# A change to a kernel

A Trainium2 kernel in Tile for eight cores. Each change is traced through the code before it is run; then its result is given, and at the end why.

## The inputs

From the reference program:

~~~python
kernel_name = 'mk_recurrent_d1_jaxref_r4_f56dfe'
_drawn_inputs = setup_float32
def setup_float32(seed: int=0):
    np.random.seed(seed)
    _w = jnp.asarray
    def _L0_attn_setup():
        import jax, jax.numpy as jnp
        import numpy as np
        HEADS = 16
        key = jax.random.key(0)
        ks = jax.random.split(key, 5)
        B, T, D = (2, 512, 512)
        s = 0.02
        return {'x': jax.random.normal(ks[0], (B, T, D), dtype=jnp.float32), 'Wq': jax.random.normal(ks[1], (D, D), dtype=jnp.float32) * s, 'Wk': jax.random.normal(ks[2], (D, D), dtype=jnp.float32) * s, 'Wv': jax.random.normal(ks[3], (D, D), dtype=jnp.float32) * s, 'Wo': jax.random.normal(ks[4], (D, D), dtype=jnp.float32) * s}
    _L0_attn_in = _L0_attn_setup()
    def _L0_ffn_setup():
        import jax, jax.numpy as jnp
        import numpy as np
        LN_EPS = 1e-05
        Q_EPS = 1e-05
        def ternary_quantize(w):
            scale = jnp.mean(jnp.abs(w))
            return jnp.clip(jnp.round(w / (scale + Q_EPS)), -1.0, 1.0)
        def layernorm(x, gamma, beta):
            mu = jnp.mean(x, axis=-1, keepdims=True)
            var = jnp.mean(jnp.square(x - mu), axis=-1, keepdims=True)
            return (x - mu) * jax.lax.rsqrt(var + LN_EPS) * gamma + beta
        key = jax.random.key(0)
        k_x, k_w = jax.random.split(key)
        B, S, D_IN, D_OUT = (4, 512, 512, 512)
        x = jax.random.normal(k_x, (B, S, D_IN), dtype=jnp.float32)
        std = np.sqrt(2.0 / D_OUT).astype(np.float32)
        weight = jax.random.normal(k_w, (D_OUT, D_IN), dtype=jnp.float32) * std
        bias = jnp.zeros((D_OUT,), dtype=jnp.float32)
        ln_gamma = jnp.ones((D_IN,), dtype=jnp.float32)
        ln_beta = jnp.zeros((D_IN,), dtype=jnp.float32)
        return {'x': x, 'weight': weight, 'bias': bias, 'ln_gamma': ln_gamma, 'ln_beta': ln_beta}
    _L0_ffn_in = _L0_ffn_setup()
    _d = {'L0_attn_x': _L0_attn_in['x'], 'L0_attn_Wq': _L0_attn_in['Wq'], 'L0_attn_Wk': _L0_attn_in['Wk'], 'L0_attn_Wv': _L0_attn_in['Wv'], 'L0_attn_Wo': _L0_attn_in['Wo'], 'L0_ffn_weight': _L0_ffn_in['weight'], 'L0_ffn_bias': _L0_ffn_in['bias'], 'L0_ffn_ln_gamma': _L0_ffn_in['ln_gamma'], 'L0_ffn_ln_beta': _L0_ffn_in['ln_beta']}
    _x0 = _d['L0_attn_x']
    _d['L0_attn_x'] = jax.random.normal(jax.random.fold_in(jax.random.key(0), 1), (2, 2048, 512), dtype=_x0.dtype)
    del _x0
    return _d
def setup_float32(seed=0):
    import zlib
    import numpy as np
    out = dict(_drawn_inputs(seed))
    spreads = {'L0_ffn_bias': (0.0, 0.8), 'L0_ffn_ln_gamma': (1.0, 0.6), 'L0_ffn_ln_beta': (0.0, 0.8)}
    factors = {'L0_attn_Wq': 8.0, 'L0_attn_Wk': 8.0}
    for name, (base, spread) in spreads.items():
        noise = np.random.default_rng([zlib.crc32(name.encode()), seed]).standard_normal(out[name].shape)
        drawn = base * np.exp(spread * noise) if base else spread * noise
        out[name] = jnp.asarray(drawn.astype(out[name].dtype))
    for name, factor in factors.items():
        out[name] = (out[name] * factor).astype(out[name].dtype)
    return out
def setup_inputs():
    return {k: jnp.asarray(v).astype(jnp.bfloat16) for k, v in setup_float32(0).items()}
~~~

## The kernel

This version passes the check below.

~~~python
from concourse import bass, mybir
ACT = mybir.ActivationFunctionType
OP = mybir.AluOpType
BF = mybir.dt.bfloat16
F32 = mybir.dt.float32
ENG = mybir.EngineType
N_CORES = 8
GROUPS = [list(range(N_CORES))]
T = 2048
D = 512
P = 128
NT = T // P
DH = 32
CW = 48
VW = 4 * CW
SCALE = 1.0 / (T ** 0.5)
EPS = 1e-5
CHUNKS = [(0, 256), (256, 512), (768, 512), (1280, 512), (1792, 256)]
OWN_TILES = [[0, 4], [1], [2], [3]]
ACT_EVAC = (0, 1)
BG = 0.42
DIRECT = (3, 4)
def input_shard_spec():
    eight = ("core_a", "core_b", "hbm")
    return {
        "L0_attn_x": ("core_a", None, None),
        "L0_attn_Wq": (None, eight),
        "L0_attn_Wk": (None, eight),
        "L0_attn_Wv": (None, eight),
    }
def kernel(tc, ins, outs):
    nc = tc.nc
    x, out = ins["L0_attn_x"], outs[0]
    pid = nc.sync.partition_id()
    grp = nc.sync.snap(pid % 4)
    with (
        tc.sbuf_pool(name="const", bufs=1) as cst,
        tc.sbuf_pool(name="data", bufs=1) as dat,
        tc.sbuf_pool(name="work", bufs=2) as wrk,
        tc.sbuf_pool(name="probs", bufs=12) as prb,
        tc.sbuf_pool(name="hold", bufs=3) as hld,
        tc.psum_pool(name="ps_s", bufs=2) as ps_s,
        tc.psum_pool(name="ps_a", bufs=1) as ps_a,
        tc.psum_pool(name="ps_m", bufs=2) as ps_m,
    ):
        def bank(shape, dt, name):
            return ps_m.tile(shape, dt, name=name, tag="bank")
        def evac(on_act, dst, src):
            if on_act:
                nc.scalar.copy(dst, src)
            else:
                nc.vector.tensor_copy(dst, src)
        def own_of(i):
            k = next(k for k, m in enumerate(OWN_TILES) if i in m)
            r0 = sum(CHUNKS[m][1] // 4 for m in OWN_TILES[k] if m < i)
            return k, r0, CHUNKS[i][1] // 4
        xown = [dat.tile([P, D], BF, name=f"xown{k}") for k in range(4)]
        ends = x[:, :, :].rearrange("o (q r) d -> (o q) r d", r=256)[0:8:7, bass.ds(grp * 64, 64), :]
        nc.sync.dma_start(out=xown[0][:], in_=ends)
        for i in (1, 2, 3):
            t0, w = CHUNKS[i]
            src = x[0:1, t0:t0 + w, :][:, bass.ds(grp * P, P), :].rearrange("o p d -> (o p) d")
            nc.sync.dma_start(out=xown[i][:], in_=src)
        wsb = {}
        for name in ("Wk", "Wq", "Wv"):
            w = cst.tile([P, 4, 64], BF, name=f"w_{name}")
            nc.scalar.dma_start(out=w[:], in_=ins[f"L0_attn_{name}"][:, :].rearrange("(k p) c -> p k c", p=P))
            wsb[name] = w
        fw = cst.tile([P, 4, D], BF, name="fw")
        nc.sync.dma_start(out=fw[:], in_=ins["L0_ffn_weight"][:, :].rearrange("(k p) c -> p k c", p=P))
        wo = cst.tile([P, 4, D], BF, name="wo")
        gb = cst.tile([8, P], BF, name="gb")
        brow = cst.tile([1, D], BF, name="brow")
        def late_loads():
            nc.sync.dma_start(out=gb[0:4, :], in_=ins["L0_ffn_ln_gamma"][:].rearrange("(k p) -> k p", p=P))
            nc.sync.dma_start(out=gb[4:8, :], in_=ins["L0_ffn_ln_beta"][:].rearrange("(k p) -> k p", p=P))
            nc.sync.dma_start(out=brow[:], in_=ins["L0_ffn_bias"][:].rearrange("(o d) -> o d", o=1))
            nc.sync.dma_start(out=wo[:], in_=ins["L0_attn_Wo"][:, :].rearrange("(k p) c -> p k c", p=P))
        half = cst.tile([P, 4], F32, name="half")
        nc.gpsimd.memset(half[:], -0.5)
        idn = cst.tile([P, P], BF, name="idn")
        nc.gpsimd.memset(idn[:], 1.0)
        nc.gpsimd.affine_select(out=idn[:], in_=idn[:], pattern=[[-1, P]], base=0, channel_multiplier=1,
                                compare_op=OP.is_equal, fill=0.0)
        ones = cst.tile([1, P], BF, name="ones")
        nc.vector.memset(ones[:], 1.0)
        warm = cst.tile([1, 1], F32, name="warm")
        nc.scalar.activation(warm[:], half[0:1, 0:1], ACT.Exp)
        V = cst.tile([P, NT, VW], BF, name="V")
        fil = cst.tile([P, D], BF, name="fil")
        nc.vector.memset(fil[:], 0.0)
        hm = cst.tile([P, 2], F32, name="hm")
        nc.gpsimd.memset(hm[:], 0.0)
        for h in range(2):
            for b in range(2):
                nc.gpsimd.memset(hm[64 * b + 32 * h:64 * b + 32 * h + 32, h:h + 1], 1.0)
        ones_f = cst.tile([P, P], F32, name="ones_f")
        hot = cst.tile([P, 80], BF, name="hot")
        ind = cst.tile([64, NT], BF, name="ind")
        def late_constants():
            nc.gpsimd.memset(V[:].rearrange("p j (c e) -> p (j c) e", e=CW)[:, :, DH:CW], 1.0)
            nc.gpsimd.memset(ones_f[:], 1.0)
            nc.gpsimd.memset(hot[:], 0.0)
            nc.gpsimd.memset(hot[:, 15:48:32], 1.0)
            nc.gpsimd.memset(ind[:], 1.0)
            for m in (0, 32):
                d = ind[m:m + 32, :]
                nc.gpsimd.affine_select(out=d, in_=d, pattern=[[-1, NT]], base=-1, channel_multiplier=1,
                                        compare_op=OP.is_ge, fill=0.0)
        def spin(n):
            ps = bank([P, D], F32, "spin")
            for _ in range(n):
                nc.tensor.matmul(ps[:], lhsT=fil[:, 0:P], rhs=fil[:], start=True, stop=True)
        stt = [cst.tile([P, 6], F32, name=f"st{k}") for k in range(4)]
        mv = [cst.tile([P, 2], F32, name=f"mv{k}") for k in range(4)]
        rs = [cst.tile([P, 1], F32, name=f"rs{k}") for k in range(4)]
        xn = [dat.tile([P, D], BF, name=f"xn{k}") for k in range(4)]
        xoT = [dat.tile([P, 4, P], BF, name=f"xoT{k}") for k in range(4)]
        def stats(k):
            nc.vector.bn_stats(stt[k][:], xown[k][:])
            nc.vector.bn_aggr(mv[k][:], stt[k][:])
            nc.vector.tensor_scalar_add(rs[k][:], mv[k][:, 1:2], EPS)
            nc.gpsimd.tensor_tensor(rs[k][:], rs[k][:], half[:, 0:1], op=OP.pow)
        def norm(k):
            nc.vector.tensor_scalar(xn[k][:], xown[k][:], mv[k][:, 0:1], rs[k][:, 0:1], OP.subtract, OP.mult)
        def tr_own(k):
            tp = bank([P, 4, P], BF, "tp")
            for d in range(4):
                nc.tensor.transpose(tp[:, d, :], xn[k][:, d * P:(d + 1) * P], idn[:])
            yield 0.3
            evac(True, xoT[k][:], tp[:])
        def send(dst, src, **pattern):
            cc, sems = link
            sem = sems.pop(0)
            inc = cc.remote_dma_broadcast_einops(dst, src, remote_sem=sem, **pattern)
            cc.wait_inc(sem, inc, acquire=[dst])
        xg = [dat.tile([P, N_CORES, 4, w // 4], BF, name=f"xg{i}") for i, (t0, w) in enumerate(CHUNKS)]
        def share(i):
            k, r0, n = own_of(i)
            send(xg[i][:], xoT[k][:, :, r0:r0 + n], repeat="R p k f -> S p R k f")
        qT, kT = {}, {}
        def proj_kq(i, name):
            t0, w = CHUNKS[i]
            ps = bank([P, 4, w // 4], F32, "proj")
            for k in range(4):
                for b in range(2):
                    nc.tensor.matmul(ps[64 * b:64 * b + 64, :, :], lhsT=wsb[name][:, k, :],
                                     rhs=xg[i][:, 4 * b:4 * b + 4, k, :], start=k == 0, stop=k == 3,
                                     tile_position=(0, 64 * b), skip_group_check=True)
                yield w * 0.00055
            src = ps[:].rearrange("p g f -> p (g f)")
            if name == "Wk":
                kT[i] = dat.tile([P, w], BF, name=f"k{i}")
                evac(i in ACT_EVAC, kT[i][:], src)
            else:
                qT[i] = [dat.tile([P, w], BF, name=f"q{i}{h}") for h in range(2)]
                for h in range(2):
                    if h == 0 and i in ACT_EVAC:
                        nc.scalar.activation(qT[i][h][:], src, ACT.Copy, scale=hm[:, h:h + 1])
                    else:
                        nc.vector.tensor_scalar(qT[i][h][:], src, hm[:, h:h + 1], None, OP.mult)
        def proj_v(i, part=0):
            t0, w = CHUNKS[i]
            n = w // 4
            per = P // n
            ps = bank([P, 2, 2, 64], F32, "vps")
            for a in range(2):
                for b in range(2):
                    for k in range(4):
                        for u in range(per):
                            g = (2 * part + a) * per + u
                            nc.tensor.matmul(ps[u * n:(u + 1) * n, a, b, :], lhsT=xg[i][:, 4 * b + g, k, :],
                                             rhs=wsb["Wv"][:, k, :], start=k == 0, stop=k == 3,
                                             tile_position=(0, u * n), skip_group_check=True)
                    yield 0.16
            j = t0 // P + 2 * part
            dst = V[:, j:j + 2, :].rearrange("p j (c e) -> p (j c) e", e=CW)[:, :, 0:DH]
            nc.vector.tensor_scalar_mul(dst, ps[:].rearrange("p a b (h e) -> p (a b h) e", e=DH), 0.5)
        def key_tile(j):
            for i, (t0, w) in enumerate(CHUNKS):
                if t0 <= j * P < t0 + w:
                    return i, (j * P - t0) // P
        mine = [dat.tile([P, 2, w], BF, name=f"mine{i}") for i, (t0, w) in enumerate(CHUNKS)]
        acc, probs, held, onorm = {}, {}, {}, {}
        def make_bins(i):
            t0, w = CHUNKS[i]
            segs = [(j, max(0, j * P - t0), w - max(0, j * P - t0)) for j in range((t0 + w) // P)]
            first = segs[:1]
            diag = [s for s in segs[1:] if s[0] * P >= t0]
            full = [s for s in segs[1:] if s[0] * P < t0]
            bins = []
            for s in first + diag + full:
                for b in bins:
                    if sum(q[2] for q in b) + s[2] <= 512:
                        b.append(s)
                        break
                else:
                    bins.append([s])
            return bins
        BINS = [make_bins(i) for i in range(len(CHUNKS))]
        def scores(i, q, h):
            t0, w = CHUNKS[i]
            b = BINS[i][q]
            sc = ps_s.tile([P, 2, 512], F32, name="sc")
            at = 0
            for (j, off, n) in b:
                kp, ka = key_tile(j)
                for c in range(2):
                    r = slice(64 * c, 64 * c + 64)
                    nc.tensor.matmul(sc[:, c, at:at + n], lhsT=kT[kp][r, ka * P:(ka + 1) * P],
                                     rhs=qT[i][h][r, off:off + n], start=True, stop=True, tile_position=(64 * c, 0))
                at += n
            pt = prb.tile([P, 2, 512], BF, name="pt")
            nc.scalar.activation(pt[:, :, 0:at], sc[:, :, 0:at], ACT.Exp, scale=SCALE)
            at = 0
            for (j, off, n) in b:
                if j * P >= t0:
                    d = pt[:, :, at:at + P]
                    nc.gpsimd.affine_select(out=d, in_=d, pattern=[[0, 2], [1, P]], base=0,
                                            channel_multiplier=-1, compare_op=OP.is_ge, fill=1.0)
                at += n
            probs[i, q, h] = pt
        def masked(dst, i, a, start):
            j = CHUNKS[i][0] // P + a
            nc.tensor.matmul(dst, lhsT=ind[:, j:j + 1].broadcast_to([64, P]), rhs=vtot[:], start=start, stop=True,
                             skip_group_check=True)
        def values(i, q, h):
            t0, w = CHUNKS[i]
            b = BINS[i][q]
            nb = w // 256
            first = q == 0 and h == 0
            last = q == len(BINS[i]) - 1 and h == 1
            if first:
                acc[i] = ps_a.tile([P, 2, 512], F32, name="acc")
            pt = probs.pop((i, q, h))
            if last and i in DIRECT:
                for a in range(w // P):
                    masked(acc[i][:, a // 2, (a % 2) * VW:(a % 2 + 1) * VW], i, a, False)
            fresh = set(range(nb)) if first else set()
            at = 0
            for z, (j, off, n) in enumerate(b):
                for bt in range(2):
                    c = 2 * bt + h
                    for a in range(off // P, w // P):
                        c0 = (a % 2) * VW + c * CW
                        s0 = at + a * P - off
                        nc.tensor.matmul(acc[i][:, a // 2, c0:c0 + CW], lhsT=pt[:, bt, s0:s0 + P],
                                         rhs=V[:, j, c * CW:(c + 1) * CW], start=a // 2 in fresh,
                                         stop=last and z == len(b) - 1, skip_group_check=True)
                        fresh.discard(a // 2)
                at += n
            if last:
                if i in DIRECT:
                    normalise(i, acc.pop(i)[:, 0:nb, 0:2 * VW])
                else:
                    hd = hld.tile([P, 2, 2 * VW], F32, name="held")
                    nc.vector.tensor_copy(hd[:, 0:nb, :], acc.pop(i)[:, 0:nb, 0:2 * VW])
                    held[i] = hd
        def add_masked(i):
            nb = CHUNKS[i][1] // 256
            h = held.pop(i)
            for z in range(nb):
                ps = bank([P, 2 * VW], F32, "mps")
                for a in range(2):
                    masked(ps[:, a * VW:(a + 1) * VW], i, 2 * z + a, True)
                yield 0.2
                nc.vector.tensor_tensor(h[:, z, :], h[:, z, :], ps[:], OP.add)
            normalise(i, h[:, 0:nb, :])
        def normalise(i, src):
            t0, w = CHUNKS[i]
            nb = w // 256
            s = src.rearrange("p z (c e) -> p z c e", e=CW)
            rec = wrk.tile([P, 2, 8], F32, name="rec")
            nc.vector.reciprocal(rec[:, 0:nb, :].unsqueeze(3), s[:, :, :, DH:DH + 1])
            o = wrk.tile([P, 4, 2, 2, 64], BF, name="o")
            for z in range(nb):
                ot = o[:, 2 * z:2 * z + 2, :, :, :].rearrange("p a b u e -> p (a b) u e")
                nc.vector.tensor_tensor(ot[:, :, 0, :].rearrange("p c (h e) -> p c h e", e=DH),
                                        s[:, z, :, 0:DH].rearrange("p (c h) e -> p c h e", h=2),
                                        rec[:, z, :].rearrange("p (c h) -> p c h", h=2).unsqueeze(3)
                                        .broadcast_to([P, 4, 2, DH]), OP.mult)
            oo = o[:, 0:w // P, :, :, :].rearrange("p a b u e -> p (a b) u e")
            nc.vector.tensor_copy(oo[:, :, 1, :], oo[:, :, 0, :])
            onorm[i] = o
        recvs = [dat.tile([P, N_CORES, w // 4], BF, name=f"recv{i}") for i, (t0, w) in enumerate(CHUNKS)]
        gots = [dat.tile([P, N_CORES, D], BF, name=f"got{k}") for k in range(4)]
        def swap(i):
            t0, w = CHUNKS[i]
            n = w // 4
            o = onorm.pop(i)
            tp = bank([P, 2, w], BF, "tp")
            for a in range(w // P):
                for b in range(2):
                    nc.tensor.transpose(tp[:, b, a * P:(a + 1) * P], o[:, a, b, :, :].rearrange("p u e -> p (u e)"), idn[:])
                yield 0.16
            nc.vector.tensor_copy(mine[i][:], tp[:])
            send(recvs[i][:], mine[i][:].rearrange("p b (g f) -> p (b g) f", f=n), rearrange="R p S f -> S p R f")
        vtot = cst.tile([64, VW], BF, name="vtot")
        def tile_sums():
            ps = bank([64, VW], F32, "vs")
            for j in range(NT):
                nc.tensor.matmul(ps[:], lhsT=hot[:, 15 - j:79 - j], rhs=V[:, j, :], start=j == 0, stop=j == NT - 1)
                if j % 4 == 3:
                    yield 0.4
            nc.vector.tensor_copy(vtot[:], ps[:])
            nc.vector.tensor_tensor(vtot[32:64, :], ps[32:64, :], vtot[32:64, :], OP.subtract)
        wqT = cst.tile([P, 4, D], BF, name="wqT")
        wgT = cst.tile([P, 4, D], BF, name="wgT")
        gbT = cst.tile([P, 8], F32, name="gbT")
        betaB = cst.tile([P, 4, P], BF, name="betaB")
        bias2 = cst.tile([P, D], F32, name="bias2")
        wqn = cst.tile([P, 4, D], BF, name="wqn")
        tot = cst.tile([P, 1], F32, name="tot")
        cc2 = cst.tile([P, 4], F32, name="cc2")
        fwf = fw[:].rearrange("p k c -> p (k c)")
        def weight_sum():
            nc.scalar.activation(wqn[:].rearrange("p k c -> p (k c)"), fwf, ACT.Abs, accum_out=tot[:])
        def quantize():
            ps = bank([P, 1], F32, "totp")
            nc.tensor.matmul(ps[:], lhsT=ones_f[:], rhs=tot[:], start=True, stop=True)
            thr = cst.tile([P, 2], F32, name="thr")
            c = 0.5 / (D * D)
            nc.vector.tensor_scalar(thr[:, 0:1], ps[:], c, 0.5 * EPS, OP.mult, OP.add)
            nc.vector.tensor_scalar(thr[:, 1:2], ps[:], -c, -0.5 * EPS, OP.mult, OP.add)
            lo = cst.tile([P, 4 * D], BF, name="lo")
            nc.vector.tensor_scalar(lo[:], fwf, thr[:, 1:2], None, OP.is_lt)
            wqf = wqn[:].rearrange("p k c -> p (k c)")
            nc.vector.tensor_scalar(wqf, fwf, thr[:, 0:1], None, OP.is_gt)
            nc.vector.tensor_tensor(wqf, wqf, lo[:], OP.subtract)
        def gate_terms():
            tg = bank([P, 8], BF, "tg")
            nc.tensor.transpose(tg[:], gb[:], idn[0:8, 0:8])
            yield 0.1
            nc.vector.tensor_copy(gbT[:], tg[:])
            nc.vector.tensor_copy(betaB[:], gbT[:, 4:8].unsqueeze(2).broadcast_to([P, 4, P]))
            den = cst.tile([P, 4], F32, name="den2")
            for k in range(4):
                nc.vector.tensor_scalar(den[:, k:k + 1], mv[k][:, 1:2], 1.0 + EPS, EPS * EPS, OP.mult, OP.add)
            nc.vector.reciprocal(den[:], den[:])
            for k in range(4):
                nc.vector.scalar_tensor_tensor(cc2[:, k:k + 1], mv[k][:, 1:2], EPS, den[:, k:k + 1],
                                               op0=OP.add, op1=OP.mult)
            root = cst.tile([P, 4], F32, name="root")
            nc.gpsimd.memset(root[:], 0.5)
            nc.gpsimd.tensor_tensor(cc2[:], cc2[:], root[:], op=OP.pow)
        def quant_tr(k0):
            tp = bank([P, 2, D], BF, "tp")
            for k in range(2):
                for a in range(4):
                    nc.tensor.transpose(tp[:, k, a * P:(a + 1) * P], wqn[:, a, (k0 + k) * P:(k0 + k + 1) * P], idn[:])
                yield 0.3
            nc.vector.tensor_copy(wqT[:, k0:k0 + 2, :], tp[:])
        def gate_bias():
            ps = bank([P, D], F32, "bps")
            nc.tensor.matmul(ps[:], lhsT=ones[:], rhs=brow[:], start=True, stop=False)
            for k in range(4):
                nc.tensor.matmul(ps[:], lhsT=betaB[:, k, :], rhs=wqT[:, k, :], start=False, stop=k == 3)
                yield 0.27
            nc.vector.tensor_copy(bias2[:], ps[:])
            for k in range(4):
                nc.vector.tensor_scalar(wgT[:, k, :], wqT[:, k, :], gbT[:, k:k + 1], None, OP.mult)
        gate = [cst.tile([P, D], F32, name=f"gate{k}") for k in range(4)]
        def make_gate(a):
            ps = bank([P, D], F32, "hps")
            for k in range(4):
                nc.tensor.matmul(ps[:], lhsT=xoT[a][:, k, :], rhs=wgT[:, k, :], start=k == 0, stop=k == 3)
                yield 0.27
            h = wrk.tile([P, D], F32, name="h")
            nc.vector.scalar_tensor_tensor(h[:], ps[:], cc2[:, a:a + 1], bias2[:], op0=OP.mult, op1=OP.add)
            th = wrk.tile([P, D], F32, name="th")
            nc.scalar.activation(th[:], h[:], ACT.Tanh, scale=0.5)
            nc.vector.scalar_tensor_tensor(gate[a][:], th[:], 1.0, h[:], op0=OP.add, op1=OP.mult)
        def deliver(i):
            t0, w = CHUNKS[i]
            own, r0, n = own_of(i)
            rows = slice(r0, r0 + n)
            recv, got = recvs[i], gots[own]
            ps = [bank([P, D], F32, "ops") for u in range(2)]
            for k in range(4):
                for u in range(2):
                    r = slice(64 * u, 64 * u + 64)
                    nc.tensor.matmul(ps[u][rows, :], lhsT=recv[r, 2 * k + u, :], rhs=wo[r, k, :], start=k == 0,
                                     stop=k == 3, tile_position=(64 * u, r0), skip_group_check=True)
                yield 0.27
            sg = wrk.tile([P, D], F32, name="sg")
            nc.vector.tensor_copy(sg[rows, :], ps[0][rows, :])
            nc.vector.tensor_tensor(sg[rows, :], ps[1][rows, :], sg[rows, :], OP.add)
            nc.vector.tensor_tensor(sg[rows, :], sg[rows, :], gate[own][rows, :], OP.mult)
            fin = wrk.tile([P, D], BF, name="fin")
            nc.vector.tensor_tensor(fin[rows, :], sg[rows, :], xown[own][rows, :], OP.add)
            send(got[rows, :, :], fin[rows, :], repeat="R p f -> S p R f")
            for b in range(2):
                dst = out[b, t0:t0 + w, :].rearrange("(g i) d -> i g d", g=4)
                nc.sync.dma_start(out=dst, in_=got[rows, 4 * b:4 * b + 4, :])
        order = [(i, q) for i in range(len(CHUNKS)) for q in range(len(BINS[i]))]
        u0 = [2 * order.index((i, 0)) for i in range(len(CHUNKS))]
        tasks, done, state = [], set(), {"now": 0, "budget": 0.0, "cur": None}
        def task(name, at, f, *a):
            tasks.append((name, at, f, a))
        def call(f):
            f()
            return iter(())
        def step():
            if state["cur"] is None:
                for t in tasks:
                    if t[1] <= state["now"]:
                        tasks.remove(t)
                        state["cur"] = (t[0], t[2](*t[3]))
                        break
                else:
                    return False
            name, gen = state["cur"]
            try:
                state["budget"] -= next(gen)
            except StopIteration:
                done.add(name)
                state["cur"] = None
                return False
            return True
        def background():
            state["budget"] = min(state["budget"] + BG, BG)
            while state["budget"] > 0 and step():
                pass
        def finished(*names):
            for n in names:
                while n not in done:
                    if state["cur"] is None:
                        t = next(t for t in tasks if t[0] == n)
                        tasks.remove(t)
                        state["cur"] = (t[0], t[2](*t[3]))
                    step()
                if state["cur"] and state["cur"][0] == n:
                    state["cur"] = None
        def run(*gens):
            for g in gens:
                for _ in g:
                    pass
        task("v1", 2, proj_v, 1, 0)
        task("v1b", 2, proj_v, 1, 1)
        task("k2", 3, proj_kq, 2, "Wk")
        task("q2", 3, proj_kq, 2, "Wq")
        task("v2", 3, proj_v, 2, 0)
        task("v2b", 3, proj_v, 2, 1)
        task("qa", 3, quant_tr, 0)
        task("qb", 3, quant_tr, 2)
        task("k3", u0[2] + 2, proj_kq, 3, "Wk")
        task("q3", u0[2] + 2, proj_kq, 3, "Wq")
        task("v3", u0[2] + 2, proj_v, 3, 0)
        task("v3b", u0[2] + 2, proj_v, 3, 1)
        task("gt", u0[2] + 2, gate_terms)
        task("gb", u0[2] + 4, gate_bias)
        task("g0", u0[2] + 2, make_gate, 0)
        task("v4", u0[2] + 9, proj_v, 4)
        task("sums", u0[3], tile_sums)
        task("m0", u0[3] + 2, add_masked, 0)
        task("m1", u0[3] + 3, add_masked, 1)
        task("k4", u0[3] + 4, proj_kq, 4, "Wk")
        task("s0", u0[3] + 6, swap, 0)
        task("m2", u0[3] + 7, add_masked, 2)
        task("s1", u0[3] + 7, swap, 1)
        task("g1", u0[3] + 8, make_gate, 1)
        task("s2", u0[3] + 9, swap, 2)
        task("q4", u0[3] + 9, proj_kq, 4, "Wq")
        task("d0", u0[3] + 12, deliver, 0)
        task("g2", u0[3] + 12, make_gate, 2)
        task("d1", u0[3] + 14, deliver, 1)
        task("g3", u0[3] + 14, make_gate, 3)
        task("d2", u0[3] + 18, deliver, 2)
        task("s3", u0[4] + 6, swap, 3)
        task("d3", u0[4] + 11, deliver, 3)
        queue = []
        def drain(keep):
            for _ in range(2):
                if len(queue) <= keep:
                    return
                i, q, h = queue[0]
                if (q, h) == (0, 0):
                    if i and len(queue) < keep + 3 and state["now"] < 2 * len(order):
                        return
                if i and q == 0 and h == 0:
                    finished(*(n for n in (f"v{i}", f"v{i}b") if any(t[0] == n for t in tasks) or
                               state["cur"] and state["cur"][0] == n))
                if i in DIRECT and q == len(BINS[i]) - 1:
                    finished("sums")
                values(*queue.pop(0))
        link = [None, None]
        shared = [t[:] for t in (*xg, *recvs, *gots)]
        with (
            tc.manual_schedule(engines={ENG.PE, ENG.DVE, ENG.Activation, ENG.Pool}),
            tc.collective(replica_groups=GROUPS, shared_outs=shared, sems=15) as cc,
        ):
            link[:] = cc, list(cc.sems)
            late_constants()
            spin(14)
            stats(0)
            stats(1)
            norm(0)
            run(tr_own(0))
            share(0)
            norm(1)
            run(tr_own(1))
            share(1)
            spin(7)
            weight_sum()
            stats(2)
            stats(3)
            norm(2)
            norm(3)
            run(proj_kq(0, "Wk"), proj_kq(0, "Wq"))
            run(tr_own(2))
            share(2)
            late_loads()
            for z, (i, q) in enumerate(order):
                for h in range(2):
                    state["now"] = 2 * z + h
                    if q == 0 and h == 0 and i > 1:
                        finished(f"k{i}", f"q{i}")
                    scores(i, q, h)
                    queue.append((i, q, h))
                    background()
                    if z == 0 and h == 1:
                        run(tr_own(3))
                        share(3)
                        share(4)
                        run(proj_v(0), proj_kq(1, "Wk"), proj_kq(1, "Wq"))
                        quantize()
                    drain(4)
            state["now"] += 1
            finished(*(t[0] for t in list(tasks)))
            while queue:
                drain(0)
            run(swap(4), deliver(4))
~~~

## The check

Each version is built for the chip and then run in the instruction-level simulator with its race detector on. The run must end, and the outputs must be finite and agree with the reference within bounds. A version can fail by a data race, a semaphore race, a deadlock, NaN or inf, wrong values, a read of memory that it has not written, or a refusal by the build. The simulator fills memory that was never written with NaN and refuses most reads of bytes that still belong to an earlier tile. Tile gives a tile its slot at its first write; tiles of one tag take their slots in the order in which the code first writes them, while other ready work may be reordered; a deadlock over slots is found when the kernel is built.

## Change 1, to the kernel above

~~~diff
--- before.py
+++ after.py
@@ -1,4 +1,5 @@
 from concourse import bass, mybir
+from concourse.replica_groups import get_cc_xor_peer_info
 ACT = mybir.ActivationFunctionType
 OP = mybir.AluOpType
 BF = mybir.dt.bfloat16
@@ -134,6 +135,18 @@
             sem = sems.pop(0)
             inc = cc.remote_dma_broadcast_einops(dst, src, remote_sem=sem, **pattern)
             cc.wait_inc(sem, inc, acquire=[dst])
+        def gather(got, rows):
+            cc, sems = link
+            sem = sems.pop(0)
+            for arm in tc.SwitchCoreId([ENG.Pool], n=128):
+                rank = arm.logical % N_CORES
+                to = [get_cc_xor_peer_info(arm.logical ^ rank ^ r, r, node_id_4=arm.node_id_4) for r in range(N_CORES)]
+                if rank:
+                    cc.remote_dma(got[rows, rank, :], got[rows, 0, :], remote_sem=sem, pid=to[rank].peer_pid,
+                                  routing_id=to[rank].peer_routing_id, dma_engine_mask=to[rank].peer_dma_mask)
+                else:
+                    total = sum(bin(to[r].peer_dma_mask).count("1") for r in range(1, N_CORES))
+                    cc.wait_inc(sem, total, acquire=[got[rows, :, :]])
         xg = [dat.tile([P, N_CORES, 4, w // 4], BF, name=f"xg{i}") for i, (t0, w) in enumerate(CHUNKS)]
         def share(i):
             k, r0, n = own_of(i)
@@ -386,9 +399,8 @@
             nc.vector.tensor_copy(sg[rows, :], ps[0][rows, :])
             nc.vector.tensor_tensor(sg[rows, :], ps[1][rows, :], sg[rows, :], OP.add)
             nc.vector.tensor_tensor(sg[rows, :], sg[rows, :], gate[own][rows, :], OP.mult)
-            fin = wrk.tile([P, D], BF, name="fin")
-            nc.vector.tensor_tensor(fin[rows, :], sg[rows, :], xown[own][rows, :], OP.add)
-            send(got[rows, :, :], fin[rows, :], repeat="R p f -> S p R f")
+            nc.vector.tensor_tensor(got[rows, 0, :], sg[rows, :], xown[own][rows, :], OP.add)
+            gather(got, rows)
             for b in range(2):
                 dst = out[b, t0:t0 + w, :].rearrange("(g i) d -> i g d", g=4)
                 nc.sync.dma_start(out=dst, in_=got[rows, 4 * b:4 * b + 4, :])
@@ -468,6 +480,7 @@
         task("d2", u0[3] + 18, deliver, 2)
         task("s3", u0[4] + 6, swap, 3)
         task("d3", u0[4] + 11, deliver, 3)
+        blank = [gots[k][:, r, :] for k in range(4) for r in range(1, N_CORES)]
         queue = []
         def drain(keep):
             for _ in range(2):
@@ -518,6 +531,10 @@
                     scores(i, q, h)
                     queue.append((i, q, h))
                     background()
+                    if blank and i == 2 and q > 3:
+                        for _ in range(3):
+                            if blank:
+                                nc.gpsimd.memset(blank.pop(), 0.0)
                     if z == 0 and h == 1:
                         run(tr_own(3))
                         share(3)
~~~

### Trace

1. The hunks in order.
- Import: adds `get_cc_xor_peer_info`.
- New `gather(got, rows)`: pops one semaphore. It opens `tc.SwitchCoreId([ENG.Pool], n=128)`. Ranks 1 to 7 issue `cc.remote_dma` from slot 0 into slot `rank`; rank 0 issues only `cc.wait_inc`.
- `deliver`: the `fin` tile is gone. DVE writes the result into `got[rows, 0, :]`, and `gather` replaces the broadcast `send`. The two output DMAs stay.
- `blank`: a list of 28 slices `gots[k][:, r, :]`, k 0..3, r 1..7.
- Main loop: Pool memsets up to three of them per half step while `i == 2 and q > 3`.

2. Semaphore count. The collective has `sems=15`. `share` pops for five chunks, `swap` for five and `deliver` for five through `gather`: 15 pops, none left over. The pop happens once per `gather`, outside the arm loop, so all arms of one delivery name the same semaphore.

3. Peer arithmetic. For an arm with logical id 5, rank is 5 and `to[5]` calls the helper with `5 ^ 5 ^ 5 = 5` and 5. If the helper takes a core and an xor mask, the peer is core 0. For logical 13, rank is 5, the first argument is 13 and the peer is 8, rank 0 of the second group of eight. On rank 0, `to[r]` is called with `0 ^ 0 ^ r = r` and r, which is the same call that sender r makes for `to[rank]`. The masks summed in `total` are therefore those the seven senders use. Whether a send raises the semaphore by exactly one per mask bit lies in the library and is not printed. By construction both sides come from one table, so no mismatch is visible.

4. Can another increment meet rank 0's wait? Each delivery has a semaphore of its own and one wait on it. The seven senders add to it once each, and the wait is for the whole sum. No partial threshold is used, so the shared-semaphore trap for DMA counts in the Trainium skill's DMA page does not arise. Ranks 1 to 7 receive nothing on it and wait for nothing. No cyclic wait appears, since senders depend only on `swap` data that every core still broadcasts.

5. Slot use. Old broadcast: `repeat="R p f -> S p R f"` put sender R's rows in slot R on every core. New: sender `rank` writes slot `rank` on rank 0, and rank 0 has its own result in slot 0. On rank 0, `got[rows, 4*b:4*b+4, :]` therefore holds the four ranks of batch b, as before. Rows are 0:64 for chunk 0, 64:128 for chunk 4, and 0:128 for the others, agreeing with `own_of`. Each row is 512 bf16.

6. The new DVE operand: `got[rows, 0, :]` is bf16 SBUF, and its inputs are `sg` fp32 and `xown` bf16 at the same start partition. `rows` starts at 0 or 64 for all three operands, so the inputs share a quadrant and the operation is an ordinary one. For chunks 0 and 4, which share `gots[0]`, the rows are disjoint. The removed `fin` frees space and `got` does not grow.

7. Blank coverage. Chunk 2 has t0 768 and w 512, so its segments are j = 0..9. Bins: [0], [6], [7,9], [8], then [1] to [5], nine bins. `q > 3` covers q = 4..8, with two h each, ten trips. Nine trips clear 27 slices and the tenth clears the last. All 28 are written, over all 128 partitions, before chunk 3 begins. The output DMAs on ranks 1 to 7 thus read finite bytes: slot 0 is the core's own result, slots 1 to 7 are zeros. No unwritten read remains on those cores.

8. Does rank 0's memset race with a peer's remote write to the same slot? The last memset is in Pool's stream before the scores of chunk 3. The earliest `gather` is in `deliver(0)`, listed for `u0[3] + 12`. A peer's `deliver(0)` reads `recvs[0]`, which waits for rank 0's `swap(0)` send.

9. The Pool page says that a later Pool instruction may start while other Q7 cores still finish an earlier one, so issue order alone does not close step 8. A stronger chain exists: chunk 3's diagonal bins are q = 1..3, their `affine_select` follows the memsets on Pool, and PE waits for it in `values(3, 1, 0)`, index `u0[3] + 2`, drained near `u0[3] + 6`. `swap(0)` is queued behind `sums` (1.6), `m0` (0.2), `m1` (0.4) and `k4` (0.56) at 0.42 per half step, which is more than six half steps. Its transposes thus come about at or after that wait in PE's stream. The chain memset, mask, PE, DVE copy into `mine[0]`, send, peer receive, peer gather appears to order them. It is not exact to the half step, so a small doubt stays.

10. On ranks 1 to 7, what does `out` become? The lines are unchanged: `dst = out[b, t0:t0 + w, :]` and `in_=got[rows, 4 * b:4 * b + 4, :]`, run on every core with no rank condition. Take rank 5, chunk 1, n = 128. For b = 0, slot 0 holds rank 5's own rows, which belong to batch 1 and group 1, but they are written to batch 0, group 0. Slots 1 to 3 write zeros. For b = 1, slots 4 to 7 are all zeros. Slot 5, the right place for its result, is filled only on rank 0. In this chunk, rank 5's `out` is almost wholly zero, and its one non-zero block is misplaced.

11. Is that output examined? `input_shard_spec` shards inputs only, and nothing printed declares `out` as sharded or as belonging to rank 0. The kernel writes the full range `out[b, t0:t0 + w, :]` on every core, and before the change the broadcast gave every core all eight slots. That reads as a replicated output each core must hold complete. The comparison code is not printed; if it takes only the first core's copy, rank 0's complete `out` would satisfy it.

12. Rank 0's arrival. Its output DMAs read `got` after `wait_inc(..., acquire=[got[rows, :, :]])`, which names all slots, so the read is held until all seven have landed. On senders, the output DMA and the remote DMA both only read slot 0, so they do not conflict.

13. Weighing. Semaphore totals, slots on rank 0, initialisation and operands hold up. The riskiest access for ordering is the memset of rank 0's slots against remote writes, apparently ordered through the chunk 3 masks. What is certain on every schedule is that seven of the eight cores end with zeros and, in each chunk, a misplaced block in `out`. The forecast is finite but wrong values, with the remaining chance resting on a comparison that looks at core 0 alone.

Verdict before the run: it gives wrong values (chance of passing: 36 in 100).

### Result

The version passed the check.

## Why change 1 passed

A near version read memory that it had not written, or went out of bounds:

~~~text
concourse.bass_interp.WorkerFailure: Worker process crashed during simulation: 2 (exit code 1), 3 (exit code 1), 5 (exit code 1), 6 (exit code 1)
Worker 2 raised RuntimeError: Attempt to read data for sbuf tensor got0_195 (id: 62) accessed memory that's partially uninitialized
(The other workers' errors are in this exception's `raised`, and on stderr.)
~~~

From that version to this one:

~~~diff
--- before.py
+++ after.py
@@ -481,4 +481,5 @@
         task("s3", u0[4] + 6, swap, 3)
         task("d3", u0[4] + 11, deliver, 3)
+        blank = [gots[k][:, r, :] for k in range(4) for r in range(1, N_CORES)]
         queue = []
         def drain(keep):
@@ -531,4 +532,8 @@
                     queue.append((i, q, h))
                     background()
+                    if blank and i == 2 and q > 3:
+                        for _ in range(3):
+                            if blank:
+                                nc.gpsimd.memset(blank.pop(), 0.0)
                     if z == 0 and h == 1:
                         run(tr_own(3))
~~~

On rank 0 the seven `cc.remote_dma` pushes fill slots 1 to 7 and DVE fills slot 0. `acquire=[got[rows, :, :]]` makes the output DMAs wait for them, so rank 0's `out` is complete.

On the other cores nobody sends into slots 1 to 7, yet both output DMAs still read all eight. The place most easily broken is that read. The near version lacked `blank`, and worker 2 stopped on `got0_195`, "partially uninitialized". `nc.gpsimd.memset(blank.pop(), 0.0)` writes those bytes: ten half steps (q 4 to 8, two h each) cover 28 slices.

The memsets must also precede the pushes into rank 0. A peer's first push needs rank 0's `swap(0)` send. Chunk 3's `affine_select` masks follow the memsets on the same partitions, and PE waits for a mask in `values(3, 1, 0)`. The chain likely orders them, and the detector reported nothing.

Ranks 1 to 7 still end with zeros and, in each chunk, one block of their own rows, written where rank 0's rows belong. The pass shows that the check does not hold those copies to the reference; likely it compares only one that is complete. That rule comes from the result, not from the code or a skill page.

On a chip. No chip run of this version is shown, and a pass in the simulator leaves that open.

The trace in hindsight. Steps 11 and 13 went wrong. Step 10 read the other cores' `out` correctly, but step 13 called this a fault "certain on every schedule", assuming that every copy is compared. Step 11 had noted that the comparison is not printed, yet took `out` for an output that each core must hold complete. The printed code pointed to rank 0: only the `else` arm waits for peers, and the `blank` zeros cannot be results, serving only to make reads on other ranks legal. The passing version does have the incomplete copies that step 10 named.

Step 4 says ranks 1 to 7 "wait for nothing". The join pads their count to the largest arm total, so their output DMAs have a padded count to meet.

Step 9 puts `values(3, 1, 0)` near `u0[3] + 6`. With `keep + 3`, the first pair of chunk 3 leaves the queue at `u0[3] + 6` and this one at `u0[3] + 7`. Its chain stands, though the exact place of `swap(0)` was not counted.

To carry over. When a broadcast to all cores becomes a gather to one, check that the other cores' remaining reads find written bytes and that those writes precede the peers' pushes; then settle separately which core's output is compared.
